# A change to a kernel

A Trainium2 kernel in raw Bass. Each change is traced through the code before it is run; then its result is given, and at the end why.

## The inputs

From the reference program:

~~~python
kernel_name = 'mk_recurrent_d1_jaxref_r8_d65e1a'
~~~

The reference program's inputs, by name, type and shape:

~~~text
L0_attn_x: float32 [4, 512, 128]
L0_attn_Wq: float32 [128, 4096]
L0_attn_Wk: float32 [128, 4096]
L0_attn_Wv: float32 [128, 4096]
L0_attn_Wo: float32 [4096, 128]
L0_attn_bo: float32 [128]
L0_ffn_wqkv: float32 [2, 128, 1536]
L0_ffn_q_scale: float32 [2, 64]
L0_ffn_k_scale: float32 [2, 64]
L0_ffn_wo: float32 [2, 512, 128]
L0_ffn_ln_g: float32 [2, 128]
L0_ffn_ln_b: float32 [2, 128]
L0_ffn_w1: float32 [2, 128, 682]
L0_ffn_b1: float32 [2, 682]
L0_ffn_w2: float32 [2, 341, 128]
L0_ffn_b2: float32 [2, 128]
~~~

## The kernel

This version passes the check below. Parts that the changes do not touch are left out, as marked.

~~~python
import concourse.bass as bass
from concourse import mybir
from contextlib import ExitStack
FP32 = mybir.dt.float32
I32 = mybir.dt.int32
ALU = mybir.AluOpType
ACT = mybir.ActivationFunctionType
AX_X = mybir.AxisListType.X
BATCH, SEQ, DIM = 4, 512, 128
TOKENS = BATCH * SEQ
P = 128
LH, LD = 64, 64
LSCALE = LD ** -0.5
LEPS = 1e-6
DEPTH, FH, FD, WIN = 2, 8, 64, 64
INNER = FH * FD
HID = int(DIM * 4 * 2 / 3)
QK_SCALE = 8.0
LN_EPS = 1e-5
NORM_FLOOR_SQ = 1e-24
MASKED = -1e30
RSQRT_GUESS = 0x5F3759DF + 1
CT = 64
CHUNKS = TOKENS // (2 * CT)
HALF = P // 2
QT = SEQ // P
UNITS = DEPTH * BATCH
HID_TILES = [(f * P, min(P, HID - f * P)) for f in range(-(-HID // P))]
LANES = 2
KEYS = WIN + P
def nth(i, per_turn, k=0):
    return i * per_turn + k + 1
# ... lines 33 to 35 left out
RSQRT_STEPS = 11
def rsqrt(nc, dve, y, x, work, stepped, before):
    steps = [lambda: nc.vector.tensor_scalar(work.bitcast(I32), x.bitcast(I32), 1, -1,
                                             ALU.logical_shift_right, ALU.bitwise_xor),
             lambda: nc.vector.tensor_scalar(y.bitcast(I32), work.bitcast(I32), RSQRT_GUESS, None, ALU.add)]
    for _ in range(3):
        steps += [lambda: nc.vector.scalar_tensor_tensor(out=work, in0=y, scalar=-0.5, in1=y,
                                                         op0=ALU.mult, op1=ALU.mult),
                  lambda: nc.vector.tensor_tensor(work, work, x, ALU.mult),
                  lambda: nc.vector.scalar_tensor_tensor(out=y, in0=work, scalar=1.5, in1=y,
                                                         op0=ALU.add, op1=ALU.mult)]
    for k, step in enumerate(steps):
        step().then_inc(stepped, 1)
        dve.wait_ge(stepped, before + k + 1)
def build(nc, x, wq, wk, wv, wo, bo, wqkv, q_scale, k_scale, fwo, ln_g, ln_b,
          w1, b1, w2, b2, rot, out):
    with ExitStack() as ctx:
        def sb(name, shape, dtype=FP32, scope=ctx):
            return scope.enter_context(nc.sbuf_tensor(name, shape, dtype))
        keep = {
            "x_tok": sb("x_tok", [P, CHUNKS, DIM]),
            "xn_t": sb("xn_t", [P, TOKENS]),
            "gate": sb("gate", [P, CHUNKS, DIM]),
            "ident": sb("ident", [P, P]),
            "lin_w": sb("lin_w", [P, 3, LH * LD]),
            "psum": ctx.enter_context(nc.psum_tensor("psum", [P, 8, 512], FP32)),
            "lin_w_in": ctx.enter_context(nc.semaphore("lin_w_in")),
        }
        with ExitStack() as scope:
            keep["res"] = sb("res", [P, BATCH, SEQ], FP32, scope)
# ... lines 66 to 68 left out
        linear_branch(nc, keep, wo, bo, out)
class GateWeights:
    W_DMAS = 2 + len(HID_TILES)
    VEC_DMAS = DEPTH * (2 + 3 + 2 * len(HID_TILES))
    VECS = 3 + 2 * len(HID_TILES)
    def __init__(self, nc, scope, wqkv, q_scale, k_scale, fwo, ln_g, ln_b, w1, b1, w2, b2, rot):
        def sb(name, shape):
            return scope.enter_context(nc.sbuf_tensor(name, shape, FP32))
        def sem(name):
            return scope.enter_context(nc.semaphore(name))
# ... lines 79 to 99 left out
    def load_first(self, sp):
        _, q_scale, k_scale, _, ln_g, ln_b, _, b1, _, b2, rot = self.dram
        self.load_layer(sp, 0, lambda name: None)
        sp.dma_start(self.rot[:, :, :, :, :].rearrange("p a b t d -> p (a b t d)"), rot).then_inc(self.tab_in, 16)
        sp.wait_ge(self.vec_zero, 1)
        for layer in range(DEPTH):
            for n, scale in enumerate((q_scale, k_scale)):
                sp.dma_start(self.qk_gain[:, layer, n, :], scale[layer].partition_broadcast(P)) \
                    .then_inc(self.vec_in, 16)
            for n, src in enumerate((ln_g, ln_b, b2)):
                sp.dma_start(self.vec[:, layer, n:n + 1], src[layer].unsqueeze(1)).then_inc(self.vec_in, 16)
            for part in range(2):
                for f, (f0, m) in enumerate(HID_TILES):
                    n = 3 + part * len(HID_TILES) + f
                    sp.dma_start(self.vec[0:m, layer, n:n + 1],
                                 b1[layer][part * HID + f0:part * HID + f0 + m].unsqueeze(1)).then_inc(self.vec_in, 16)
def normalise_input(nc, keep, x, weights):
    x_tok, xn_t, res, ident, psum = (keep[n] for n in ("x_tok", "xn_t", "res", "ident", "psum"))
    x_by_chunk = x.rearrange("b t d -> (b t) d").rearrange("(h c s) d -> h s c d", h=2, s=CT)
    with ExitStack() as ctx:
        def sb(name, shape):
            return ctx.enter_context(nc.sbuf_tensor(name, shape, FP32))
        def sem(name):
            return ctx.enter_context(nc.semaphore(name))
        xc = sb("xc", [P, CHUNKS, DIM])
        xsq = sb("xsq", [P, CHUNKS, DIM])
        stat = sb("stat", [P, 4, CHUNKS])
        x_in = sem("x_in")
# ... lines 128 to 130 left out
        turned, xn_t_ready = sem("turned"), sem("xn_t_ready")
        block = ctx.enter_context(nc.Block())
        def per_token(row):
            return stat[:, row, :].unsqueeze(2).broadcast_to([P, CHUNKS, DIM])
        @block.sync
        def _(sp):
            for h in range(2):
                sp.dma_start(x_tok[h * HALF:(h + 1) * HALF, :, :], x_by_chunk[h]).then_inc(x_in, 16)
            weights.load_first(sp)
        @block.gpsimd
        def _(pool):
            nc.gpsimd.memset(weights.vec[:, :, :], 0.0).then_inc(weights.vec_zero, 1)
            nc.gpsimd.memset(ident[:, :], 0.0).then_inc(ident_zero, 1)
            pool.wait_ge(ident_zero, 1)
            nc.gpsimd.affine_select(out=ident[:, :], in_=ident[:, :], compare_op=ALU.not_equal, fill=1.0,
                                    base=0, pattern=[[-1, P]], channel_multiplier=1).then_inc(ident_ready, 1)
        @block.vector
        def _(dve):
            dve.wait_ge(x_in, 32)
            nc.vector.reduce_sum(stat[:, 0, :], x_tok[:, :, :], AX_X).then_inc(stat_step, 1)
            dve.wait_ge(stat_step, 1)
            nc.vector.tensor_scalar(stat[:, 1, :], stat[:, 0, :], 1.0 / DIM, None, ALU.mult).then_inc(stat_step, 1)
            dve.wait_ge(stat_step, 2)
            nc.vector.tensor_tensor(xc[:, :, :], x_tok[:, :, :], per_token(1), ALU.subtract).then_inc(centred, 1)
            dve.wait_ge(squared, 1)
            nc.vector.reduce_sum(stat[:, 2, :], xsq[:, :, :], AX_X).then_inc(stat_step, 1)
            dve.wait_ge(stat_step, 3)
            nc.vector.tensor_scalar(stat[:, 3, :], stat[:, 2, :], 1.0 / DIM, LN_EPS, ALU.mult, ALU.add) \
                .then_inc(stat_step, 1)
            dve.wait_ge(stat_step, 4)
            rsqrt(nc, dve, stat[:, 0, :], stat[:, 3, :], stat[:, 1, :], rsqrt_step, 0)
            nc.vector.tensor_tensor(xc[:, :, :], xc[:, :, :], per_token(0), ALU.mult).then_inc(xn_ready, 1)
            dve.wait_ge(xn_t_ready, CHUNKS // 4)
            nc.vector.tensor_copy(xn_t[:, :], res[:, :, :].rearrange("p b t -> p (b t)"))
        @block.scalar
        def _(act):
            act.wait_ge(centred, 1)
            nc.scalar.activation(xsq[:, :, :], xc[:, :, :], ACT.Square).then_inc(squared, 1)
            flat = res[:, :, :].rearrange("p b t -> p (b t)")
            by_chunk = flat.rearrange("p (h c s) -> p c h s", h=2, s=CT)
            for g in range(CHUNKS // 4):
                act.wait_ge(turned, g + 1)
                src = psum[:, g, :].rearrange("p (c h s) -> p c h s", c=4, h=2)
                nc.scalar.activation(by_chunk[:, 4 * g:4 * g + 4], src, ACT.Copy).then_inc(xn_t_ready, 1)
        @block.tensor
        def _(pe):
            pe.wait_ge(ident_ready, 1)
            pe.wait_ge(xn_ready, 1)
            for c in range(CHUNKS):
                turn = nc.tensor.transpose(psum[:, c // 4, (c % 4) * P:(c % 4 + 1) * P], xc[:, c, :], ident[:, :])
                if c % 4 == 3:
                    turn.then_inc(turned, 1)
def gate_branch(nc, keep, weights, lin_w):
    res, gate, ident, psum = (keep[n] for n in ("res", "gate", "ident", "psum"))
    with ExitStack() as ctx:
        def sb(name, shape):
            return ctx.enter_context(nc.sbuf_tensor(name, shape, FP32))
        def sem(name):
            return ctx.enter_context(nc.semaphore(name))
# ... lines 190 to 199 left out
        v_tok = sb("v_tok", [P, LANES, QT, INNER])
# ... lines 201 to 238 left out
        silu_ready, gate_turned, gate_ready = sem("silu_ready"), sem("gate_turned"), sem("gate_ready")
        block = ctx.enter_context(nc.Block())
        NF = len(HID_TILES)
        VEC_DMAS, W_DMAS = weights.VEC_DMAS, weights.W_DMAS
        PAIRS_OF_SEQ = BATCH // LANES
        SPLIT_F = 1
        TILES = LANES * QT
        STEPS = 2 * TILES
        HH = FH // 2
        LANE_BANK = [2, 7]
        G_BANK = [0, 3, 5]
        A_BANK = [1, 4, 6]
        def slot_bank(s):
            return 3 + 2 * (s % 2)
        TURN_BANK = slot_bank(0)
# ... lines 254 to 256 left out
        def _(sp):
            for n, src in enumerate(lin_w):
                sp.dma_start(keep["lin_w"][:, n, :], src).then_inc(keep["lin_w_in"], 16)
            with sp.Fori(1, DEPTH) as layer:
                before = layer * PAIRS_OF_SEQ - 1
                last_use = {"wqkv": (qkv_ready, nth(before, TILES, TILES - 1)),
                            "fwo": (wo_ready, nth(before, LANES, LANES - 1)),
                            "w1": (hidden_ready, nth(before, LANES * NF, LANES * NF - 1)),
                            "w2": (w2_ready, nth(before, LANES, LANES - 1))}
                weights.load_layer(sp, layer, lambda name: sp.wait_ge(*last_use[name]))
# ... lines 267 to 314 left out
        def _(act):
# ... lines 316 to 355 left out
            def gelu(u, l, tiles=range(NF)):
                for f in tiles:
                    m = HID_TILES[f][1]
                    act.wait_ge(hidden_ready, nth(u, LANES * NF, l * NF + f))
                    nc.scalar.activation(ffn[l][0:m, f, :], psum[0:m, G_BANK[f], :], ACT.Gelu,
                                         bias=b1_sb[0:m, 1, f:f + 1]).then_inc(gelu_ready, 1)
            with act.Fori(0, DEPTH) as layer:
                with act.Fori(0, PAIRS_OF_SEQ) as b:
# ... lines 364 to 382 left out
                    gelu(u, 1)
            act.wait_ge(unit_done, UNITS)
            by_chunk = res[:, :, :].rearrange("p b t -> p (b t)").rearrange("p (h c s) -> p c h s", h=2, s=CT)
            chunks = v_tok[:, 0].rearrange("p b t -> p (b t)").rearrange("p (c h s) -> p c h s", h=2, s=CT)
            nc.scalar.activation(chunks, by_chunk, ACT.Silu).then_inc(silu_ready, 1)
            for g in range(CHUNKS // 4):
                act.wait_ge(gate_turned, g + 1)
                nc.scalar.activation(gate[:, 4 * g:4 * g + 4, :].rearrange("p c n -> p (c n)"), psum[:, g, :],
                                     ACT.Copy).then_inc(gate_ready, 1)
        @block.vector
        def _(dve):
            dve.wait_ge(tab_in, 16)
            dve.wait_ge(vec_in, VEC_DMAS * 16)
            dve.wait_ge(consts, 8)
            def shift_into(dst, src):
                nc.vector.tensor_copy(dst[0:HALF, :], src[0:HALF])
                nc.vector.memset(dst[HALF:P, 0:1], 0.0)
# ... lines 400 to 543 left out
        def _(pe):
            pe.wait_ge(consts, 8)
            def project(u, g):
                lane, t = g % LANES, g // LANES
                if g < LANES:
                    pe.wait_ge(h_ready, nth(u, LANES, lane))
                if g:
                    pe.wait_ge(sq_ready, nth(u, TILES, g - 1))
                    pe.wait_ge(v_ready, nth(u, TILES, g - 1))
                for n in range(3):
                    last = nc.tensor.matmul(psum[:, n, :], h_t[:, lane, t * P:(t + 1) * P],
                                            wqkv_sb[:, n * INNER:(n + 1) * INNER], start=True, stop=True)
                last.then_inc(qkv_ready, 1)
# ... lines 557 to 638 left out
            with pe.Fori(0, DEPTH) as layer:
                wait_alone(pe, wqkv_in, nth(layer, 16, 15))
                with pe.Fori(0, PAIRS_OF_SEQ) as b:
# ... lines 642 to 672 left out
                    project_hidden(u, 1)
            pe.wait_ge(silu_ready, 1)
            chunks = v_tok[:, 0].rearrange("p b (c n) -> p (b c) n", n=P)
            for c in range(CHUNKS):
                last = nc.tensor.transpose(psum[:, c // 4, (c % 4) * P:(c % 4 + 1) * P], chunks[:, c, :], ident[:, :])
                if c % 4 == 3:
                    last.then_inc(gate_turned, 1)
def linear_branch(nc, keep, wo, bo, out):
    x_tok, xn_t, gate, psum, lin_w = (keep[n] for n in ("x_tok", "xn_t", "gate", "psum", "lin_w"))
    NG = 4
    GH = LH // NG
    NT = 8
    GT = CT // NT
    Y_PIECE = LD // 4
    Y_BANK = 6
    UNITS_OF_TURN = [("k", 0), ("q", 0), ("k", 1), ("q", 1), ("k", 2), ("q", 2), ("k", 3), ("q", 3),
                     ("v", 0), ("v", 1), ("v", 2), ("v", 3)] + [("out", g) for g in range(NT)]
    SLOT_OF = {unit: n % 3 for n, unit in enumerate(UNITS_OF_TURN)}
    PER = {"k": NG, "q": NG, "v": NG, "out": NT}
    WEIGHT = {"q": 0, "k": 1, "v": 2}
    with ExitStack() as ctx:
        def sb(name, shape, dtype=FP32):
            return ctx.enter_context(nc.sbuf_tensor(name, shape, dtype))
        def sem(name):
            return ctx.enter_context(nc.semaphore(name))
        wo_sb = sb("wo_sb", [P, LD, DIM])
        bo_sb = sb("bo_sb", [P, DIM])
        eps_sb = sb("eps_sb", [P, 1])
        q_s = sb("q_s", [P, CT, LH])
        v_s = sb("v_s", [P, CT, LD + 2])
        o_s = sb("o_s", [P, LD, CT])
        k_acc = sb("k_acc", [P, GH, CT])
        k_sum = sb("k_sum", [P, CT])
        denom = sb("denom", [P, 2, 2, GT])
        recip = sb("recip", [P, 2, 2, GT])
        y_sb = sb("y_sb", [P, DIM])
        y_step = sb("y_step", [P, 2, DIM])
        wo_in, eps_ready = sem("lin_wo_in"), sem("eps_ready")
        filled = {kind: sem(f"{kind}_filled") for kind in PER}
        taken = {kind: sem(f"{kind}_taken") for kind in PER}
        tree_step, ksum_ready = sem("tree_step"), sem("ksum_ready")
        denom_ready, recip_ready = sem("denom_ready"), sem("recip_ready")
        y_filled, y_taken, y_chain = sem("y_filled"), sem("y_taken"), sem("y_chain")
        o_ready, stored = sem("o_ready"), sem("stored")
        block = ctx.enter_context(nc.Block())
        def slot(kind, g):
            first = 2 * SLOT_OF[kind, g]
            return psum[:, first:first + 2, :].rearrange("p a c -> p (a c)")
        def by_head(kind, g):
            return slot(kind, g).rearrange("p (n s) -> p n s", s=CT)
        def by_token(g):
            return slot("out", g).rearrange("p (s c) -> p s c", c=P)
        @block.sync
        def _(sp):
            rows = wo.rearrange("(i j) n -> i j n", j=LD)
            for h in range(2):
                sp.dma_start(wo_sb[h * HALF:(h + 1) * HALF, :, :], rows).then_inc(wo_in, 16)
            sp.dma_start(bo_sb[:, :], bo.partition_broadcast(P)).then_inc(wo_in, 16)
            out_by_chunk = out.rearrange("b t d -> (b t) d").rearrange("(h c s) d -> h c s d", h=2, s=CT)
            for c in range(CHUNKS):
                sp.wait_ge(o_ready, c + 1)
                for h in range(2):
                    sp.dma_start(out_by_chunk[h, c], x_tok[h * HALF:(h + 1) * HALF, c, :]).then_inc(stored, 16)
            sp.wait_ge(stored, CHUNKS * 2 * 16)
        @block.gpsimd
        def _(pool):
            nc.gpsimd.memset(eps_sb[:, :], LEPS / LSCALE).then_inc(eps_ready, 1)
            pool.wait_ge(wo_in, 3 * 16)
            def sum_heads(t):
                pool.wait_ge(taken["k"], nth(t, NG, NG - 1))
                for k, n in enumerate((8, 4, 2)):
                    nc.gpsimd.tensor_tensor(k_acc[:, 0:n, :], k_acc[:, 0:n, :], k_acc[:, n:2 * n, :], ALU.add) \
                        .then_inc(tree_step, 1)
                    pool.wait_ge(tree_step, nth(t, 4, k))
                nc.gpsimd.tensor_tensor(k_sum[:, :], k_acc[:, 0, :], k_acc[:, 1, :], ALU.add).then_inc(tree_step, 1)
                pool.wait_ge(tree_step, nth(t, 4, 3))
                if t:
                    pool.wait_ge(filled["out"], nth(t - 1, NT, NT - 1))
                nc.gpsimd.tensor_copy(v_s[:, :, LD:LD + 1], k_sum[:, :].unsqueeze(2)).then_inc(ksum_ready, 1)
            def finish(c):
                pool.wait_ge(y_taken, c + 1)
                nc.gpsimd.tensor_tensor(y_step[:, 0, :], y_sb[:, :], bo_sb[:, :], ALU.add).then_inc(y_chain, 1)
                pool.wait_ge(y_chain, nth(c, 2))
                nc.gpsimd.tensor_tensor(y_step[:, 1, :], y_step[:, 0, :], gate[:, c, :], ALU.mult).then_inc(y_chain, 1)
                pool.wait_ge(y_chain, nth(c, 2, 1))
                nc.gpsimd.tensor_tensor(x_tok[:, c, :], y_step[:, 1, :], x_tok[:, c, :], ALU.add).then_inc(o_ready, 1)
            for t in range(CHUNKS):
                sum_heads(t)
                if t:
                    finish(t - 1)
            finish(CHUNKS - 1)
        @block.scalar
        def _(act):
            act.wait_ge(eps_ready, 1)
            def take_q(t, g):
                act.wait_ge(filled["q"], nth(t, NG, g))
                nc.scalar.activation(q_s[:, :, g * GH:(g + 1) * GH], by_head("q", g).rearrange("p n s -> p s n"),
                                     ACT.Relu).then_inc(taken["q"], 1)
            def take_denominators(t, g):
                act.wait_ge(filled["out"], nth(t, NT, g))
                if g < 4 and t:
                    act.wait_ge(recip_ready, nth(t - 1, NT // 2, NT // 2 - 2 + g // 2))
                if g >= 4:
                    act.wait_ge(recip_ready, nth(t, NT // 2, g // 2 - 2))
                nc.scalar.activation(denom[:, g // 2 % 2, g % 2, :], by_token(g)[:, :, LD], ACT.Identity,
                                     bias=eps_sb[:, 0:1]).then_inc(denom_ready, 1)
            def take_y(c):
                act.wait_ge(y_filled, c + 1)
                if c:
                    act.wait_ge(o_ready, c)
                nc.scalar.activation(y_sb[:, :], psum[:, Y_BANK, 0:DIM], ACT.Copy).then_inc(y_taken, 1)
            for t in range(CHUNKS):
                for g in range(NG):
                    take_q(t, g)
                if t:
                    take_y(t - 1)
                for g in range(NT):
                    take_denominators(t, g)
            take_y(CHUNKS - 1)
        @block.vector
        def _(dve):
            def sum_k(t, g):
                dve.wait_ge(filled["k"], nth(t, NG, g))
                if g == 0:
                    if t:
                        dve.wait_ge(ksum_ready, t)
                    nc.vector.tensor_scalar(k_acc[:, :, :], by_head("k", g), 0.0, None, ALU.max).then_inc(taken["k"], 1)
                else:
                    dve.wait_ge(taken["k"], nth(t, NG, g - 1))
                    nc.vector.scalar_tensor_tensor(out=k_acc[:, :, :], in0=by_head("k", g), scalar=0.0,
                                                   in1=k_acc[:, :, :], op0=ALU.max, op1=ALU.add) \
                        .then_inc(taken["k"], 1)
            def scale_v(t, g):
                dve.wait_ge(ksum_ready, t + 1)
                dve.wait_ge(filled["v"], nth(t, NG, g))
                nc.vector.tensor_tensor(v_s[:, :, g * GH:(g + 1) * GH], by_head("v", g).rearrange("p n s -> p s n"),
                                        k_sum[:, :].unsqueeze(2).broadcast_to([P, CT, GH]),
                                        ALU.mult).then_inc(taken["v"], 1)
            def invert(t, m):
                dve.wait_ge(denom_ready, nth(t, NT, 2 * m + 1))
                nc.vector.reciprocal(recip[:, m % 2, :, :], denom[:, m % 2, :, :]).then_inc(recip_ready, 1)
                dve.wait_ge(recip_ready, nth(t, NT // 2, m))
            def take_out(t, g):
                s0 = g * GT
                if t and g == 0:
                    dve.wait_ge(y_filled, t)
                by = recip[:, g // 2 % 2, g % 2, :]
                nc.vector.tensor_tensor(o_s[:, :, s0:s0 + GT], by_token(g)[:, :, 0:LD].rearrange("p s j -> p j s"),
                                        by.unsqueeze(1).broadcast_to([P, LD, GT]), ALU.mult).then_inc(taken["out"], 1)
            for t in range(CHUNKS):
                for g in range(NG):
                    sum_k(t, g)
                for g in range(NG):
                    scale_v(t, g)
                for m in range(NT // 2):
                    invert(t, m)
                    take_out(t, 2 * m)
                    take_out(t, 2 * m + 1)
        @block.tensor
        def _(pe):
            def slot_free(kind, g, t):
                place = UNITS_OF_TURN.index((kind, g))
                for back in range(1, len(UNITS_OF_TURN)):
                    before = UNITS_OF_TURN[place - back]
                    if SLOT_OF[before] == SLOT_OF[kind, g]:
                        break
                turn = t if place >= back else t - 1
                if turn >= 0:
                    pe.wait_ge(taken[before[0]], nth(turn, PER[before[0]], before[1]))
            def project(kind, g, t):
                slot_free(kind, g, t)
                for n in range(GH):
                    i = g * GH + n
                    for h in range(2):
                        last = nc.tensor.matmul(by_head(kind, g)[h * HALF:(h + 1) * HALF, n, :],
                                                lin_w[:, WEIGHT[kind], i * LD:(i + 1) * LD],
                                                xn_t[:, h * TOKENS // 2 + t * CT:h * TOKENS // 2 + (t + 1) * CT],
                                                start=True, stop=True)
                last.then_inc(filled[kind], 1)
            def pair_products(g, t):
                slot_free("out", g, t)
                if g == 0:
                    pe.wait_ge(taken["q"], nth(t, NG, NG - 1))
                    pe.wait_ge(taken["v"], nth(t, NG, NG - 1))
                for n in range(GT):
                    s = g * GT + n
                    for h in range(2):
                        rows = slice(h * HALF, (h + 1) * HALF)
                        last = nc.tensor.matmul(by_token(g)[rows, n, 0:LD + 1], q_s[rows, s, :], v_s[rows, s, 0:LD + 1],
                                                start=True, stop=True)
                last.then_inc(filled["out"], 1)
            def project_out(c, piece):
                if piece == 0:
                    if c:
                        pe.wait_ge(y_taken, c)
                    else:
                        pe.wait_ge(wo_in, 3 * 16)
                    pe.wait_ge(taken["out"], nth(c, NT, NT - 1))
                for j in range(piece * Y_PIECE, (piece + 1) * Y_PIECE):
                    for h in range(2):
                        rows = slice(h * HALF, (h + 1) * HALF)
                        last = nc.tensor.matmul(psum[rows, Y_BANK, 0:DIM], o_s[rows, j, :], wo_sb[rows, j, :],
                                                start=(j == 0), stop=(j == LD - 1))
                if piece == LD // Y_PIECE - 1:
                    last.then_inc(y_filled, 1)
            pe.wait_ge(keep["lin_w_in"], 3 * 16)
            for t in range(CHUNKS):
                for kind, g in UNITS_OF_TURN[:2 * NG]:
                    project(kind, g, t)
                if t:
                    project_out(t - 1, 0)
                project("v", 0, t)
                project("v", 1, t)
                if t:
                    project_out(t - 1, 1)
                project("v", 2, t)
                project("v", 3, t)
                if t:
                    project_out(t - 1, 2)
                    project_out(t - 1, 3)
                for g in range(NT):
                    pair_products(g, t)
            for piece in range(4):
                project_out(CHUNKS - 1, piece)
def rotary_tables():
    import numpy as np
    f32 = np.float32
    half = np.arange(0, FD, 2, dtype=f32)
    inv_freq = (f32(1.0) / np.power(f32(10000.0), half / f32(FD), dtype=f32)).astype(f32)
    t = np.arange(SEQ, dtype=f32)
    freqs = t[:, None] * inv_freq[None, :]
    freqs = np.concatenate([freqs, freqs], axis=-1)
    base = (half + f32(0.4 * FD)) / f32(1.4 * FD)
    power = (t - SEQ // 2) / f32(WIN // 2)
    scale = np.power(base[None, :], power[:, None], dtype=f32)
    scale = np.concatenate([scale, scale], axis=-1)
    sign = np.where(np.arange(FD) < FD // 2, -1.0, 1.0).astype(f32)
    cos, sin = np.cos(freqs).astype(f32), np.sin(freqs).astype(f32) * sign
    q_side = scale * f32(QK_SCALE)
    tables = np.stack([np.stack([cos * q_side, cos / scale]), np.stack([sin * q_side, sin / scale])])
    tables = tables.reshape(2, 2, QT, P, FD).transpose(3, 0, 1, 2, 4)
    return np.ascontiguousarray(tables.reshape(P, -1).astype(f32))
_INS = ["L0_attn_x", "L0_attn_Wq", "L0_attn_Wk", "L0_attn_Wv", "L0_attn_Wo", "L0_attn_bo",
        "L0_ffn_wqkv", "L0_ffn_q_scale", "L0_ffn_k_scale", "L0_ffn_wo", "L0_ffn_ln_g", "L0_ffn_ln_b",
        "L0_ffn_w1", "L0_ffn_b1", "L0_ffn_w2", "L0_ffn_b2"]
def kernel(**inputs):
# ... lines 919 to 924 left out
    for name in _INS:
        a = _np.ascontiguousarray(inputs[name])
        arrays[f"in_{name}"] = a
        args.append(nc.dram_tensor(f"in_{name}", a.shape, _mybir.dt.from_np(a.dtype), kind="ExternalInput").ap())
    tables = rotary_tables()
    arrays["rotary"] = tables
    args.append(nc.dram_tensor("rotary", tables.shape, _mybir.dt.float32, kind="ExternalInput").ap())
    args.append(nc.dram_tensor("out_0", (BATCH, SEQ, DIM), _mybir.dt.float32, kind="ExternalOutput").ap())
# ... lines 933 to 936 left out
~~~

## The check

Each version is built for the chip and then run in the instruction-level simulator with its race detector on. The run must end, and the outputs must be finite and agree with the reference within bounds. A version can fail by a data race, a semaphore race, a deadlock, NaN or inf, wrong values, a read of memory that it has not written, or a refusal by the build. The simulator fills memory that was never written with NaN and refuses most reads of bytes that still belong to an earlier tile.

## Change 1, to the kernel above

~~~diff
--- before.py
+++ after.py
@@ -23,6 +23,10 @@
 CT = 64
 CHUNKS = TOKENS // (2 * CT)
 HALF = P // 2
+TURNS = TOKENS // (4 * CT)
+WT = 2 * CT
+NO = 16
+GT = CT // NO
 QT = SEQ // P
 UNITS = DEPTH * BATCH
 HID_TILES = [(f * P, min(P, HID - f * P)) for f in range(-(-HID // P))]
@@ -53,8 +57,7 @@
         def sb(name, shape, dtype=FP32, scope=ctx):
             return scope.enter_context(nc.sbuf_tensor(name, shape, dtype))
         keep = {
-            "x_tok": sb("x_tok", [P, CHUNKS, DIM]),
-            "xn_t": sb("xn_t", [P, TOKENS]),
+            "xn_t": sb("xn_t", [P, TURNS, 2, WT]),
             "gate": sb("gate", [P, CHUNKS, DIM]),
             "ident": sb("ident", [P, P]),
             "lin_w": sb("lin_w", [P, 3, LH * LD]),
@@ -66,7 +69,7 @@
             weights = GateWeights(nc, scope, wqkv, q_scale, k_scale, fwo, ln_g, ln_b, w1, b1, w2, b2, rot)
             normalise_input(nc, keep, x, weights)
             gate_branch(nc, keep, weights, (wq, wk, wv))
-        linear_branch(nc, keep, wo, bo, out)
+        linear_branch(nc, keep, x, wo, bo, out)
 class GateWeights:
     W_DMAS = 2 + len(HID_TILES)
     VEC_DMAS = DEPTH * (2 + 3 + 2 * len(HID_TILES))
@@ -114,13 +117,14 @@
                     sp.dma_start(self.vec[0:m, layer, n:n + 1],
                                  b1[layer][part * HID + f0:part * HID + f0 + m].unsqueeze(1)).then_inc(self.vec_in, 16)
 def normalise_input(nc, keep, x, weights):
-    x_tok, xn_t, res, ident, psum = (keep[n] for n in ("x_tok", "xn_t", "res", "ident", "psum"))
-    x_by_chunk = x.rearrange("b t d -> (b t) d").rearrange("(h c s) d -> h s c d", h=2, s=CT)
+    xn_t, res, ident, psum = (keep[n] for n in ("xn_t", "res", "ident", "psum"))
+    x_by_chunk = x.rearrange("b t d -> (b t) d").rearrange("(c p) d -> p c d", p=P)
     with ExitStack() as ctx:
         def sb(name, shape):
             return ctx.enter_context(nc.sbuf_tensor(name, shape, FP32))
         def sem(name):
             return ctx.enter_context(nc.semaphore(name))
+        x_tok = sb("x_tok", [P, CHUNKS, DIM])
         xc = sb("xc", [P, CHUNKS, DIM])
         xsq = sb("xsq", [P, CHUNKS, DIM])
         stat = sb("stat", [P, 4, CHUNKS])
@@ -135,7 +139,8 @@
         @block.sync
         def _(sp):
             for h in range(2):
-                sp.dma_start(x_tok[h * HALF:(h + 1) * HALF, :, :], x_by_chunk[h]).then_inc(x_in, 16)
+                sp.dma_start(x_tok[h * HALF:(h + 1) * HALF, :, :], x_by_chunk[h * HALF:(h + 1) * HALF]) \
+                    .then_inc(x_in, 16)
             weights.load_first(sp)
         @block.gpsimd
         def _(pool):
@@ -161,17 +166,17 @@
             rsqrt(nc, dve, stat[:, 0, :], stat[:, 3, :], stat[:, 1, :], rsqrt_step, 0)
             nc.vector.tensor_tensor(xc[:, :, :], xc[:, :, :], per_token(0), ALU.mult).then_inc(xn_ready, 1)
             dve.wait_ge(xn_t_ready, CHUNKS // 4)
-            nc.vector.tensor_copy(xn_t[:, :], res[:, :, :].rearrange("p b t -> p (b t)"))
+            by_half = res[:, :, :].rearrange("p b t -> p (b t)").rearrange("p (c g h s) -> p h c g s", c=TURNS, h=2, s=GT)
+            for h in range(2):
+                nc.vector.tensor_copy(xn_t[:, :, h, :].rearrange("p c (g s) -> p c g s", s=GT), by_half[:, h])
         @block.scalar
         def _(act):
             act.wait_ge(centred, 1)
             nc.scalar.activation(xsq[:, :, :], xc[:, :, :], ACT.Square).then_inc(squared, 1)
             flat = res[:, :, :].rearrange("p b t -> p (b t)")
-            by_chunk = flat.rearrange("p (h c s) -> p c h s", h=2, s=CT)
             for g in range(CHUNKS // 4):
                 act.wait_ge(turned, g + 1)
-                src = psum[:, g, :].rearrange("p (c h s) -> p c h s", c=4, h=2)
-                nc.scalar.activation(by_chunk[:, 4 * g:4 * g + 4], src, ACT.Copy).then_inc(xn_t_ready, 1)
+                nc.scalar.activation(flat[:, g * 4 * P:(g + 1) * 4 * P], psum[:, g, :], ACT.Copy).then_inc(xn_t_ready, 1)
         @block.tensor
         def _(pe):
             pe.wait_ge(ident_ready, 1)
@@ -382,9 +387,7 @@
                     gelu(u, 0, range(SPLIT_F, NF))
                     gelu(u, 1)
             act.wait_ge(unit_done, UNITS)
-            by_chunk = res[:, :, :].rearrange("p b t -> p (b t)").rearrange("p (h c s) -> p c h s", h=2, s=CT)
-            chunks = v_tok[:, 0].rearrange("p b t -> p (b t)").rearrange("p (c h s) -> p c h s", h=2, s=CT)
-            nc.scalar.activation(chunks, by_chunk, ACT.Silu).then_inc(silu_ready, 1)
+            nc.scalar.activation(v_tok[:, 0], res[:, :, :], ACT.Silu).then_inc(silu_ready, 1)
             for g in range(CHUNKS // 4):
                 act.wait_ge(gate_turned, g + 1)
                 nc.scalar.activation(gate[:, 4 * g:4 * g + 4, :].rearrange("p c n -> p (c n)"), psum[:, g, :],
@@ -677,19 +680,24 @@
                 last = nc.tensor.transpose(psum[:, c // 4, (c % 4) * P:(c % 4 + 1) * P], chunks[:, c, :], ident[:, :])
                 if c % 4 == 3:
                     last.then_inc(gate_turned, 1)
-def linear_branch(nc, keep, wo, bo, out):
-    x_tok, xn_t, gate, psum, lin_w = (keep[n] for n in ("x_tok", "xn_t", "gate", "psum", "lin_w"))
-    NG = 4
+def linear_branch(nc, keep, x, wo, bo, out):
+    xn_t, gate, psum, lin_w = (keep[n] for n in ("xn_t", "gate", "psum", "lin_w"))
+    NG = 8
     GH = LH // NG
-    NT = 8
-    GT = CT // NT
-    Y_PIECE = LD // 4
+    NP = NG // 2
+    Y_PIECES = 4
+    Y_PIECE = LD // Y_PIECES
     Y_BANK = 6
-    UNITS_OF_TURN = [("k", 0), ("q", 0), ("k", 1), ("q", 1), ("k", 2), ("q", 2), ("k", 3), ("q", 3),
-                     ("v", 0), ("v", 1), ("v", 2), ("v", 3)] + [("out", g) for g in range(NT)]
-    SLOT_OF = {unit: n % 3 for n, unit in enumerate(UNITS_OF_TURN)}
-    PER = {"k": NG, "q": NG, "v": NG, "out": NT}
-    WEIGHT = {"q": 0, "k": 1, "v": 2}
+    UNITS_OF_TURN = []
+    for n in range(NG):
+        UNITS_OF_TURN += [("out", 2 * n), ("out", 2 * n + 1), ("k", n) if n < NP else ("late_k", n - NP)]
+    UNITS_OF_TURN += [("q", g) for g in range(NG)] + [("v", g) for g in range(NG)]
+    SLOTS = 3
+    PER = {"k": NP, "late_k": NG - NP, "q": NG, "v": NG, "out": NO}
+    WEIGHT = {"q": 0, "k": 1, "late_k": 1, "v": 2}
+    def done(kind, t, g):
+        turn = t - 1 if kind == "out" else t
+        return turn * PER[kind] + g + 1
     with ExitStack() as ctx:
         def sb(name, shape, dtype=FP32):
             return ctx.enter_context(nc.sbuf_tensor(name, shape, dtype))
@@ -698,168 +706,214 @@
         wo_sb = sb("wo_sb", [P, LD, DIM])
         bo_sb = sb("bo_sb", [P, DIM])
         eps_sb = sb("eps_sb", [P, 1])
-        q_s = sb("q_s", [P, CT, LH])
-        v_s = sb("v_s", [P, CT, LD + 2])
-        o_s = sb("o_s", [P, LD, CT])
-        k_acc = sb("k_acc", [P, GH, CT])
-        k_sum = sb("k_sum", [P, CT])
-        denom = sb("denom", [P, 2, 2, GT])
-        recip = sb("recip", [P, 2, 2, GT])
-        y_sb = sb("y_sb", [P, DIM])
-        y_step = sb("y_step", [P, 2, DIM])
+        q_s = sb("q_s", [P, WT, LH])
+        v_s = sb("v_s", [P, WT, LD + 2])
+        o_s = sb("o_s", [P, LD, WT])
+        k_acc = sb("k_acc", [P, GH, WT])
+        k_sum = sb("k_sum", [P, WT])
+        denom = sb("denom", [P, 2, 2, 2, GT])
+        recip = sb("recip", [P, 2, 2, 2, GT])
+        x_back = sb("x_back", [P, 2, 2, DIM])
+        y_sb = sb("y_sb", [P, 2, DIM])
+        spent = v_s[:, 0:WT // 4, :].rearrange("p s c -> p (s c)")
+        spent_too = v_s[:, CT:CT + WT // 4, :].rearrange("p s c -> p (s c)")
+        late_acc = spent[:, 0:GH * WT].rearrange("p (n s) -> p n s", s=WT)
+        late = [part[:, 0:GH * WT].rearrange("p (n s) -> p n s", s=WT) for part in (spent[:, GH * WT:], spent_too)]
         wo_in, eps_ready = sem("lin_wo_in"), sem("eps_ready")
+        x_back_in = [sem(f"x_back_in{n}") for n in range(2)]
         filled = {kind: sem(f"{kind}_filled") for kind in PER}
         taken = {kind: sem(f"{kind}_taken") for kind in PER}
-        tree_step, ksum_ready = sem("tree_step"), sem("ksum_ready")
+        late_added, tree_step, ksum_ready = sem("late_added"), sem("tree_step"), sem("ksum_ready")
         denom_ready, recip_ready = sem("denom_ready"), sem("recip_ready")
         y_filled, y_taken, y_chain = sem("y_filled"), sem("y_taken"), sem("y_chain")
         o_ready, stored = sem("o_ready"), sem("stored")
         block = ctx.enter_context(nc.Block())
+        def slot_of(kind, g):
+            return UNITS_OF_TURN.index((kind, g)) % SLOTS
+        def runs_in(kind, t):
+            return 1 <= t <= TURNS if kind == "out" else 0 <= t < TURNS
         def slot(kind, g):
-            first = 2 * SLOT_OF[kind, g]
+            first = 2 * slot_of(kind, g)
             return psum[:, first:first + 2, :].rearrange("p a c -> p (a c)")
         def by_head(kind, g):
-            return slot(kind, g).rearrange("p (n s) -> p n s", s=CT)
+            return slot(kind, g).rearrange("p (n s) -> p n s", s=WT)
         def by_token(g):
-            return slot("out", g).rearrange("p (s c) -> p s c", c=P)
+            return slot("out", g).rearrange("p (h s c) -> p h s c", h=2, c=P)
+        def rows_of(tensor):
+            return tensor.rearrange("b t d -> (b t) d").rearrange("(c u p) d -> c p u d", u=2, p=P)
         @block.sync
         def _(sp):
             rows = wo.rearrange("(i j) n -> i j n", j=LD)
             for h in range(2):
                 sp.dma_start(wo_sb[h * HALF:(h + 1) * HALF, :, :], rows).then_inc(wo_in, 16)
             sp.dma_start(bo_sb[:, :], bo.partition_broadcast(P)).then_inc(wo_in, 16)
-            out_by_chunk = out.rearrange("b t d -> (b t) d").rearrange("(h c s) d -> h c s d", h=2, s=CT)
-            for c in range(CHUNKS):
-                sp.wait_ge(o_ready, c + 1)
-                for h in range(2):
-                    sp.dma_start(out_by_chunk[h, c], x_tok[h * HALF:(h + 1) * HALF, c, :]).then_inc(stored, 16)
-            sp.wait_ge(stored, CHUNKS * 2 * 16)
+            for c in range(TURNS):
+                if c >= 2:
+                    sp.wait_ge(stored, (c - 1) * 16)
+                sp.dma_start(x_back[:, c % 2, :, :], rows_of(x)[c]).then_inc(x_back_in[c % 2], 16)
+                if c:
+                    sp.wait_ge(o_ready, c)
+                    sp.dma_start(rows_of(out)[c - 1], x_back[:, (c - 1) % 2, :, :]).then_inc(stored, 16)
+            sp.wait_ge(o_ready, TURNS)
+            sp.dma_start(rows_of(out)[TURNS - 1], x_back[:, (TURNS - 1) % 2, :, :]).then_inc(stored, 16)
+            sp.wait_ge(stored, TURNS * 16)
         @block.gpsimd
         def _(pool):
             nc.gpsimd.memset(eps_sb[:, :], LEPS / LSCALE).then_inc(eps_ready, 1)
             pool.wait_ge(wo_in, 3 * 16)
+            def add_late(t, n):
+                if n == 0:
+                    pool.wait_ge(taken["k"], done("k", t, NP - 1))
+                pool.wait_ge(taken["late_k"], done("late_k", t, n))
+                if n:
+                    pool.wait_ge(late_added, nth(t, NP, n - 1))
+                nc.gpsimd.tensor_tensor(late_acc, late_acc, k_acc[:, :, :] if n == 0 else late[n % 2], ALU.add) \
+                    .then_inc(late_added, 1)
             def sum_heads(t):
-                pool.wait_ge(taken["k"], nth(t, NG, NG - 1))
-                for k, n in enumerate((8, 4, 2)):
-                    nc.gpsimd.tensor_tensor(k_acc[:, 0:n, :], k_acc[:, 0:n, :], k_acc[:, n:2 * n, :], ALU.add) \
+                pool.wait_ge(late_added, nth(t, NP, NP - 1))
+                for k, n in enumerate((4, 2)):
+                    nc.gpsimd.tensor_tensor(late_acc[:, 0:n, :], late_acc[:, 0:n, :], late_acc[:, n:2 * n, :], ALU.add) \
                         .then_inc(tree_step, 1)
-                    pool.wait_ge(tree_step, nth(t, 4, k))
-                nc.gpsimd.tensor_tensor(k_sum[:, :], k_acc[:, 0, :], k_acc[:, 1, :], ALU.add).then_inc(tree_step, 1)
-                pool.wait_ge(tree_step, nth(t, 4, 3))
+                    pool.wait_ge(tree_step, nth(t, 3, k))
+                nc.gpsimd.tensor_tensor(k_sum[:, :], late_acc[:, 0, :], late_acc[:, 1, :], ALU.add).then_inc(tree_step, 1)
+                pool.wait_ge(tree_step, nth(t, 3, 2))
                 if t:
-                    pool.wait_ge(filled["out"], nth(t - 1, NT, NT - 1))
+                    pool.wait_ge(filled["out"], done("out", t, NO - 1))
                 nc.gpsimd.tensor_copy(v_s[:, :, LD:LD + 1], k_sum[:, :].unsqueeze(2)).then_inc(ksum_ready, 1)
             def finish(c):
                 pool.wait_ge(y_taken, c + 1)
-                nc.gpsimd.tensor_tensor(y_step[:, 0, :], y_sb[:, :], bo_sb[:, :], ALU.add).then_inc(y_chain, 1)
+                x_now = x_back[:, c % 2, :, :]
+                bias = bo_sb[:, :].unsqueeze(1).broadcast_to([P, 2, DIM])
+                nc.gpsimd.tensor_tensor(y_sb[:, :, :], y_sb[:, :, :], bias, ALU.add).then_inc(y_chain, 1)
                 pool.wait_ge(y_chain, nth(c, 2))
-                nc.gpsimd.tensor_tensor(y_step[:, 1, :], y_step[:, 0, :], gate[:, c, :], ALU.mult).then_inc(y_chain, 1)
+                nc.gpsimd.tensor_tensor(y_sb[:, :, :], y_sb[:, :, :], gate[:, 2 * c:2 * c + 2, :], ALU.mult) \
+                    .then_inc(y_chain, 1)
                 pool.wait_ge(y_chain, nth(c, 2, 1))
-                nc.gpsimd.tensor_tensor(x_tok[:, c, :], y_step[:, 1, :], x_tok[:, c, :], ALU.add).then_inc(o_ready, 1)
-            for t in range(CHUNKS):
+                pool.wait_ge(x_back_in[c % 2], (c // 2 + 1) * 16)
+                nc.gpsimd.tensor_tensor(x_now, y_sb[:, :, :], x_now, ALU.add).then_inc(o_ready, 1)
+            for t in range(TURNS):
+                for n in range(NG - NP):
+                    add_late(t, n)
                 sum_heads(t)
                 if t:
                     finish(t - 1)
-            finish(CHUNKS - 1)
+            finish(TURNS - 1)
         @block.scalar
         def _(act):
             act.wait_ge(eps_ready, 1)
+            def take_late_k(t, n):
+                act.wait_ge(filled["late_k"], done("late_k", t, n))
+                if n == 0 and t:
+                    act.wait_ge(filled["out"], done("out", t, NO // 2 - 1))
+                if n == 3:
+                    act.wait_ge(late_added, nth(t, NP, 1))
+                nc.scalar.activation(late_acc if n == 0 else late[n % 2], by_head("late_k", n), ACT.Relu) \
+                    .then_inc(taken["late_k"], 1)
             def take_q(t, g):
-                act.wait_ge(filled["q"], nth(t, NG, g))
+                if g == 0 and t:
+                    act.wait_ge(filled["out"], done("out", t, NO - 1))
+                act.wait_ge(filled["q"], done("q", t, g))
                 nc.scalar.activation(q_s[:, :, g * GH:(g + 1) * GH], by_head("q", g).rearrange("p n s -> p s n"),
                                      ACT.Relu).then_inc(taken["q"], 1)
             def take_denominators(t, g):
-                act.wait_ge(filled["out"], nth(t, NT, g))
-                if g < 4 and t:
-                    act.wait_ge(recip_ready, nth(t - 1, NT // 2, NT // 2 - 2 + g // 2))
-                if g >= 4:
-                    act.wait_ge(recip_ready, nth(t, NT // 2, g // 2 - 2))
-                nc.scalar.activation(denom[:, g // 2 % 2, g % 2, :], by_token(g)[:, :, LD], ACT.Identity,
+                act.wait_ge(filled["out"], done("out", t, g))
+                pair = (t - 1) * NO // 2 + g // 2
+                if pair >= 2:
+                    act.wait_ge(recip_ready, pair - 1)
+                nc.scalar.activation(denom[:, pair % 2, g % 2], by_token(g)[:, :, :, LD], ACT.Identity,
                                      bias=eps_sb[:, 0:1]).then_inc(denom_ready, 1)
             def take_y(c):
                 act.wait_ge(y_filled, c + 1)
                 if c:
                     act.wait_ge(o_ready, c)
-                nc.scalar.activation(y_sb[:, :], psum[:, Y_BANK, 0:DIM], ACT.Copy).then_inc(y_taken, 1)
-            for t in range(CHUNKS):
-                for g in range(NG):
-                    take_q(t, g)
+                nc.scalar.activation(y_sb[:, :, :], psum[:, Y_BANK:Y_BANK + 2, 0:DIM], ACT.Copy).then_inc(y_taken, 1)
+            for t in range(TURNS + 1):
+                for n in range(NG):
+                    if t:
+                        take_denominators(t, 2 * n)
+                        take_denominators(t, 2 * n + 1)
+                    if n >= NP and t < TURNS:
+                        take_late_k(t, n - NP)
+                if t < TURNS:
+                    for g in range(NG):
+                        take_q(t, g)
                 if t:
                     take_y(t - 1)
-                for g in range(NT):
-                    take_denominators(t, g)
-            take_y(CHUNKS - 1)
         @block.vector
         def _(dve):
-            def sum_k(t, g):
-                dve.wait_ge(filled["k"], nth(t, NG, g))
-                if g == 0:
+            def sum_k(t, n):
+                dve.wait_ge(filled["k"], done("k", t, n))
+                if n == 0:
                     if t:
-                        dve.wait_ge(ksum_ready, t)
-                    nc.vector.tensor_scalar(k_acc[:, :, :], by_head("k", g), 0.0, None, ALU.max).then_inc(taken["k"], 1)
+                        dve.wait_ge(late_added, nth(t - 1, NP, 0))
+                    nc.vector.tensor_scalar(k_acc[:, :, :], by_head("k", n), 0.0, None, ALU.max).then_inc(taken["k"], 1)
                 else:
-                    dve.wait_ge(taken["k"], nth(t, NG, g - 1))
-                    nc.vector.scalar_tensor_tensor(out=k_acc[:, :, :], in0=by_head("k", g), scalar=0.0,
+                    dve.wait_ge(taken["k"], done("k", t, n - 1))
+                    nc.vector.scalar_tensor_tensor(out=k_acc[:, :, :], in0=by_head("k", n), scalar=0.0,
                                                    in1=k_acc[:, :, :], op0=ALU.max, op1=ALU.add) \
                         .then_inc(taken["k"], 1)
             def scale_v(t, g):
                 dve.wait_ge(ksum_ready, t + 1)
-                dve.wait_ge(filled["v"], nth(t, NG, g))
+                dve.wait_ge(filled["v"], done("v", t, g))
                 nc.vector.tensor_tensor(v_s[:, :, g * GH:(g + 1) * GH], by_head("v", g).rearrange("p n s -> p s n"),
-                                        k_sum[:, :].unsqueeze(2).broadcast_to([P, CT, GH]),
+                                        k_sum[:, :].unsqueeze(2).broadcast_to([P, WT, GH]),
                                         ALU.mult).then_inc(taken["v"], 1)
             def invert(t, m):
-                dve.wait_ge(denom_ready, nth(t, NT, 2 * m + 1))
-                nc.vector.reciprocal(recip[:, m % 2, :, :], denom[:, m % 2, :, :]).then_inc(recip_ready, 1)
-                dve.wait_ge(recip_ready, nth(t, NT // 2, m))
+                pair = (t - 1) * NO // 2 + m
+                dve.wait_ge(denom_ready, done("out", t, 2 * m + 1))
+                nc.vector.reciprocal(recip[:, pair % 2], denom[:, pair % 2]).then_inc(recip_ready, 1)
+                dve.wait_ge(recip_ready, pair + 1)
             def take_out(t, g):
-                s0 = g * GT
-                if t and g == 0:
-                    dve.wait_ge(y_filled, t)
-                by = recip[:, g // 2 % 2, g % 2, :]
-                nc.vector.tensor_tensor(o_s[:, :, s0:s0 + GT], by_token(g)[:, :, 0:LD].rearrange("p s j -> p j s"),
-                                        by.unsqueeze(1).broadcast_to([P, LD, GT]), ALU.mult).then_inc(taken["out"], 1)
-            for t in range(CHUNKS):
-                for g in range(NG):
-                    sum_k(t, g)
-                for g in range(NG):
-                    scale_v(t, g)
-                for m in range(NT // 2):
-                    invert(t, m)
-                    take_out(t, 2 * m)
-                    take_out(t, 2 * m + 1)
+                if t > 1 and g == 0:
+                    dve.wait_ge(y_filled, t - 1)
+                pair = (t - 1) * NO // 2 + g // 2
+                by = recip[:, pair % 2, g % 2].unsqueeze(1).broadcast_to([P, LD, 2, GT])
+                to = o_s[:, :, g * 2 * GT:(g + 1) * 2 * GT].rearrange("p j (h s) -> p j h s", h=2)
+                nc.vector.tensor_tensor(to, by_token(g)[:, :, :, 0:LD].rearrange("p h s j -> p j h s"), by,
+                                        ALU.mult).then_inc(taken["out"], 1)
+            for t in range(TURNS + 1):
+                for n in range(NG):
+                    if t:
+                        invert(t, n)
+                        take_out(t, 2 * n)
+                        take_out(t, 2 * n + 1)
+                    if n < NP and t < TURNS:
+                        sum_k(t, n)
+                if t < TURNS:
+                    for g in range(NG):
+                        scale_v(t, g)
         @block.tensor
         def _(pe):
             def slot_free(kind, g, t):
                 place = UNITS_OF_TURN.index((kind, g))
-                for back in range(1, len(UNITS_OF_TURN)):
-                    before = UNITS_OF_TURN[place - back]
-                    if SLOT_OF[before] == SLOT_OF[kind, g]:
-                        break
-                turn = t if place >= back else t - 1
-                if turn >= 0:
-                    pe.wait_ge(taken[before[0]], nth(turn, PER[before[0]], before[1]))
+                for back in range(1, 3 * len(UNITS_OF_TURN)):
+                    turn = t + (place - back) // len(UNITS_OF_TURN)
+                    before, b = UNITS_OF_TURN[(place - back) % len(UNITS_OF_TURN)]
+                    if runs_in(before, turn) and slot_of(before, b) == slot_of(kind, g):
+                        pe.wait_ge(taken[before], done(before, turn, b))
+                        return
             def project(kind, g, t):
                 slot_free(kind, g, t)
+                first = NP * GH if kind == "late_k" else 0
                 for n in range(GH):
-                    i = g * GH + n
+                    i = first + g * GH + n
                     for h in range(2):
                         last = nc.tensor.matmul(by_head(kind, g)[h * HALF:(h + 1) * HALF, n, :],
-                                                lin_w[:, WEIGHT[kind], i * LD:(i + 1) * LD],
-                                                xn_t[:, h * TOKENS // 2 + t * CT:h * TOKENS // 2 + (t + 1) * CT],
+                                                lin_w[:, WEIGHT[kind], i * LD:(i + 1) * LD], xn_t[:, t, h, :],
                                                 start=True, stop=True)
                 last.then_inc(filled[kind], 1)
             def pair_products(g, t):
                 slot_free("out", g, t)
                 if g == 0:
-                    pe.wait_ge(taken["q"], nth(t, NG, NG - 1))
-                    pe.wait_ge(taken["v"], nth(t, NG, NG - 1))
+                    pe.wait_ge(taken["q"], done("q", t - 1, NG - 1))
+                    pe.wait_ge(taken["v"], done("v", t - 1, NG - 1))
                 for n in range(GT):
-                    s = g * GT + n
                     for h in range(2):
-                        rows = slice(h * HALF, (h + 1) * HALF)
-                        last = nc.tensor.matmul(by_token(g)[rows, n, 0:LD + 1], q_s[rows, s, :], v_s[rows, s, 0:LD + 1],
-                                                start=True, stop=True)
+                        for u in range(2):
+                            rows = slice(h * HALF, (h + 1) * HALF)
+                            s = u * CT + g * GT + n
+                            last = nc.tensor.matmul(by_token(g)[u * HALF:(u + 1) * HALF, h, n, 0:LD + 1],
+                                                    q_s[rows, s, :], v_s[rows, s, 0:LD + 1], start=True, stop=True)
                 last.then_inc(filled["out"], 1)
             def project_out(c, piece):
                 if piece == 0:
@@ -867,33 +921,32 @@
                         pe.wait_ge(y_taken, c)
                     else:
                         pe.wait_ge(wo_in, 3 * 16)
-                    pe.wait_ge(taken["out"], nth(c, NT, NT - 1))
+                    pe.wait_ge(taken["out"], done("out", c + 1, NO - 1))
                 for j in range(piece * Y_PIECE, (piece + 1) * Y_PIECE):
-                    for h in range(2):
-                        rows = slice(h * HALF, (h + 1) * HALF)
-                        last = nc.tensor.matmul(psum[rows, Y_BANK, 0:DIM], o_s[rows, j, :], wo_sb[rows, j, :],
+                    for u in range(2):
+                        rows = slice(u * HALF, (u + 1) * HALF)
+                        last = nc.tensor.matmul(psum[:, Y_BANK + u, 0:DIM], o_s[rows, j, :], wo_sb[rows, j, :],
                                                 start=(j == 0), stop=(j == LD - 1))
-                if piece == LD // Y_PIECE - 1:
+                if piece == Y_PIECES - 1:
                     last.then_inc(y_filled, 1)
             pe.wait_ge(keep["lin_w_in"], 3 * 16)
-            for t in range(CHUNKS):
-                for kind, g in UNITS_OF_TURN[:2 * NG]:
-                    project(kind, g, t)
-                if t:
-                    project_out(t - 1, 0)
-                project("v", 0, t)
-                project("v", 1, t)
-                if t:
-                    project_out(t - 1, 1)
-                project("v", 2, t)
-                project("v", 3, t)
-                if t:
-                    project_out(t - 1, 2)
-                    project_out(t - 1, 3)
-                for g in range(NT):
-                    pair_products(g, t)
-            for piece in range(4):
-                project_out(CHUNKS - 1, piece)
+            for t in range(TURNS + 1):
+                for n in range(NG):
+                    if t:
+                        pair_products(2 * n, t)
+                        pair_products(2 * n + 1, t)
+                    if t < TURNS:
+                        project(*(("k", n) if n < NP else ("late_k", n - NP)), t)
+                after = {("q", 1): 0, ("q", 5): 1, ("v", 1): 2, ("v", 5): 3} if t else {}
+                if t < TURNS:
+                    for kind in ("q", "v"):
+                        for g in range(NG):
+                            project(kind, g, t)
+                            if (kind, g) in after:
+                                project_out(t - 1, after[kind, g])
+                else:
+                    for piece in range(Y_PIECES):
+                        project_out(t - 1, piece)
 def rotary_tables():
     import numpy as np
     f32 = np.float32
~~~

### Trace

1. Hunks in order.
   - Constants: TURNS = 2048/256 = 8, WT = 128, NO = 16, GT = 4.
   - `build`: `x_tok` leaves `keep`; `xn_t` becomes [128, 8, 2, 128]; `x` goes to `linear_branch`.
   - `normalise_input`: local `x_tok`, token = c*128+p; two copies into `xn_t`; the ACT copies are linear.
   - `gate_branch`: Silu without permutation.
   - `linear_branch` setup: 8 groups of 8 heads, 40 units per turn over 3 PSUM slots, `late_k` held inside `v_s`, new `x_back`, `late_added`, `x_back_in`.
   - Engine bodies: new SP, Pool, ACT, DVE and PE loops; y now uses banks 6 and 7.

2. Token order. `x_tok[p, c]` is token 128c+p. The transposes place chunk c at columns 128c, and ACT writes `flat[:, g*4*P:(g+1)*4*P]`, so `res` is in natural order, as before. `by_half` has g = 2048/(8·2·4) = 32, so `xn_t[:, c, h, 4G+s]` is token 256c+8G+4h+s. Both copies have three free dims [8, 32, 4] in SBUF. `v_tok[:, 0]` and `res` are both [128, 4, 512], so `gate[:, k]` holds tokens 128k+p.

3. Does the output side invert this order? `s = u * CT + g * GT + n` gives G = 16u+g, so the token is 256c+128u+8g+4h+n. The product lands at rows u, place (h, n); `take_out` writes column 8g+4h+n of `o_s`. `project_out` takes rows u into bank 6+u with M = 128. For u=1, g=15, h=1, n=3 the column is 127 and the token 256c+255. `rows_of` and `gate[:, 2 * c:2 * c + 2, :]` agree. Both halves of `wo_sb` hold the same rows, so each u sums over all 64 heads and 64 j.

4. PSUM shapes and row tiles. A slot is 1024 fp32. `by_head` is 8×128, so each projection stays in one bank. `by_token` is 2×4×128: h picks the bank. The Trainium skill's PSUM page says two row tiles must not write one bank at once. Row tile h writes bank first+h, and in `project_out` row tile u writes bank 6+u, so they stay apart. Each y bank has its own accumulation, started at j == 0. Pair products use row start 64h and column start 64u, both legal positions.

5. Slot reuse. 40 % 3 = 1, so v7 (place 39) and the next out0 (place 0) both use slot 0. Is that a missed wait? `slot_free` walks back over turns: out0 at t=1 finds v7 at turn 0 and waits `taken["v"]` ≥ 8. out1 finds v5, k0 finds v6. At t=0, q0 finds only outs that `runs_in` rejects and needs no wait; q2 (place 26) finds late_k 3 and waits for 4. At t=8, out2 finds out0: done = 7*16+1 = 113. `taken["out"]` from DVE also covers ACT's denominator read, since `invert` waits for `denom_ready` of both groups first.

6. Late buffers. `spent` has 32*66 = 2112 elements; late_acc is 0..1023 and late[0] 1024..2047, inside tokens 0..31. late[1] is tokens 64..79. Can ACT overwrite tokens still multiplied? Outs 0..7 read tokens 0..31 and 64..95; `take_late_k(t, 0)` waits `filled["out"]` ≥ 16(t-1)+8. Groups 8..15 read 32..63 and 96..127, which are disjoint. TensorE matmuls complete in program order, so this closes.

7. Their turnover. late[1] is written at n=1 and n=3; the latter waits `late_added` ≥ 4t+2, which follows the read by add n=1. late[0] is used at n=2 only. The next turn's n=0 write comes after outs of that turn, which waited `taken["v"]`, which waited `ksum_ready`, which follows every Pool read. `k_acc` is refilled after `late_added` ≥ 4(t-1)+1, the sole Pool read of it.

8. Head sum. k covers heads 0..31 and late_k 32..63 through `first = NP * GH`. The tree 4, 2, then final is three steps, each waited. Copying `k_sum` into column 64 overlaps late_acc, but after `tree_step` ≥ 3t+3 and, for t>0, after `filled["out"]` ≥ 16t. `scale_v` follows `ksum_ready`, so all of columns 0..64 are new data; column 65 is never multiplied. Rewriting `k_sum` at t+1 needs late_k taken at t+1, which follows outs of t+1, hence all `scale_v` of t.

9. q and denominators. `take_q(t, 0)` waits for all 16 outs of t before overwriting `q_s`. Pair = 8(t-1)+m; ACT waits `recip_ready` ≥ pair-1, which is the reciprocal of pair-2. At t=1, m=2 that is 1; at t=8, m=7 the pair is 63 and the value 62. `invert` waits 16(t-1)+2m+2. `recip` reuse is two pairs apart on DVE: the old readers are ahead of the reciprocal in between, and `invert` waits for that one's `recip_ready`. For `take_out`, h and s merge in all operands, and only one tensor input is PSUM.

10. y chain. `take_out(t, 0)` for t>1 waits `y_filled` ≥ t-1, the projection of turn t-2 that last read `o_s`. `project_out(t-1)` waits `taken["out"]` ≥ 16t and `y_taken` ≥ t-1. ACT writes `y_sb` after `o_ready` ≥ c, past Pool's last read. In-place Pool steps are separated by `y_chain` 2c+1 and 2c+2.

11. x_back DMAs. At iteration c only c-1 stores have been issued when SP waits `stored` ≥ 16(c-1), so no later store can fill the count. Each parity has its own load semaphore, at most one load in flight, with Pool waiting 16(c//2+1). c=0: 16; c=2: 32; c=7: 64. The last store follows `o_ready` ≥ 8, and `stored` ends at 128.

12. Is there a cycle? At t=0 PE fills k0..3, DVE takes them, ACT takes late ones, Pool adds; late_k 3 needs two adds, which need late_k 0 and 1 only. At t=4, all outs precede q and v; Pool sums then waits `y_taken` ≥ 4; ACT's `take_y(3)` follows its q takes and needs `y_filled` 4, set after v5. v5 needs v2 taken, which needs `ksum_ready` 5, issued before Pool's `finish(3)`. No loop. At t=8 there is no k, q or v, and ACT, DVE and Pool skip the same units.

13. Space in bytes per partition. Kept: 8192+8192+512+49152 = 66048. Branch: wo, q, o 98304; v_s 33792; bo 512; eps 4; k_acc 4096; k_sum 512; denom and recip 256; x_back 2048; y_sb 1024: 140548. Total 206596 against about 208 KiB, leaving about 6,200. In normalisation `x_tok` only moves scope.

14. The hidden attention and feed-forward lines still see `res` in the old natural order. The riskiest new access is ACT's write of late_acc over live `v_s`, closed by `act.wait_ge(filled["out"], done("out", t, NO // 2 - 1))`. No fault was found; the forecast is that the version passes.

Verdict before the run: it passes the check (chance of passing: 88 in 100).

### Result

The version passed the check. It also gave the right result on a Trainium2 chip.

## Why change 1 passed

A near version failed with a semaphore race:

~~~text
SemaphoreRace: Pool (I-2376) waits for semaphore $166 x_back_in >= 16, which can be met by SP (I-2294) (incremented it to 16) and also by SP (I-2295) (incremented it to 32): on hardware the wait may pass after either.
~~~

From that version to this one:

~~~diff
--- before.py
+++ after.py
@@ -720,5 +720,6 @@
         late_acc = spent[:, 0:GH * WT].rearrange("p (n s) -> p n s", s=WT)
         late = [part[:, 0:GH * WT].rearrange("p (n s) -> p n s", s=WT) for part in (spent[:, GH * WT:], spent_too)]
-        wo_in, x_back_in, eps_ready = sem("lin_wo_in"), sem("x_back_in"), sem("eps_ready")
+        wo_in, eps_ready = sem("lin_wo_in"), sem("eps_ready")
+        x_back_in = [sem(f"x_back_in{n}") for n in range(2)]
         filled = {kind: sem(f"{kind}_filled") for kind in PER}
         taken = {kind: sem(f"{kind}_taken") for kind in PER}
@@ -750,5 +751,5 @@
                 if c >= 2:
                     sp.wait_ge(stored, (c - 1) * 16)
-                sp.dma_start(x_back[:, c % 2, :, :], rows_of(x)[c]).then_inc(x_back_in, 16)
+                sp.dma_start(x_back[:, c % 2, :, :], rows_of(x)[c]).then_inc(x_back_in[c % 2], 16)
                 if c:
                     sp.wait_ge(o_ready, c)
@@ -789,5 +790,5 @@
                     .then_inc(y_chain, 1)
                 pool.wait_ge(y_chain, nth(c, 2, 1))
-                pool.wait_ge(x_back_in, (c + 1) * 16)
+                pool.wait_ge(x_back_in[c % 2], (c // 2 + 1) * 16)
                 nc.gpsimd.tensor_tensor(x_now, y_sb[:, :, :], x_now, ALU.add).then_inc(o_ready, 1)
             for t in range(TURNS):
~~~

The easiest break is the reload of x. SP issues the loads for turns 0 and 1 with no wait between them: `if c >= 2` skips both, and `sp.wait_ge(o_ready, c)` comes after the second load.

In the near version both loads raised the one semaphore `x_back_in`. By the message, Pool's wait for 16 could be met by I-2294 (to 16) or I-2295 (to 32), likely the loads of turns 0 and 1. The deciding rule is stated by the message. The Trainium skill's DMA page gives the chip side: a DMA's 16 engines finish independently, so two DMAs in flight on one semaphore can fill a wait before the first has landed.

`x_back_in = [sem(f"x_back_in{n}") for n in range(2)]`, with `then_inc(x_back_in[c % 2], 16)`, gives each buffer its own count. Pool waits for `(c // 2 + 1) * 16`: 16 at c=0 and c=1, 32 at c=2, 64 at c=7.

Within a parity, load 2 waits for `stored` of 16. That store follows `o_ready` 1, whose Pool add had already passed its wait for 16. So at most one load per semaphore is in flight.

The near version on a chip is not run.

The trace in hindsight. The forecast was right. Step 11 decided the near version's risk: "Each parity has its own load semaphore, at most one load in flight" holds, with values 16, 32 and 64 recounted.

Step 12 is false in "which need late_k 0 and 1 only": `add_late` at n == 0 also waits `taken["k"]` for `done("k", t, NP - 1)`, which is 4 at t=0. DVE supplies it, so no cycle follows.

Other recounts hold: 113 for `taken["out"]`, 63 and 62 for the last pair, and 206596 bytes with about 6,200 left. Step 14 rested on left-out lines for the attention and feed-forward use of `res`; the pass settles that, and the token order of steps 2 and 3.

To carry over. When a change reloads a tensor through two alternating buffers by DMA, check whether two loads can be in flight on one semaphore; give each buffer its own semaphore and confirm that its next load is ordered after the wait on its previous one, or after that previous load's own increment.
